# A change to a kernel

A Trainium2 kernel in raw Bass. Each change is traced through the code before it is run; then its result is given, and at the end why.

## The inputs

The reference program's inputs, by name, type and shape:

~~~text
L0_attn_inputs: float32 [2, 2048, 1024]
L0_attn_conv_w: float32 [3, 1024, 768]
L0_attn_conv_b: float32 [768]
L0_attn_wq: float32 [256, 16, 64]
L0_attn_bq: float32 [16, 64]
L0_attn_wk: float32 [256, 16, 64]
L0_attn_bk: float32 [16, 64]
L0_attn_wv: float32 [256, 16, 64]
L0_attn_bv: float32 [16, 64]
L0_attn_wo: float32 [16, 64, 256]
L0_attn_bo: float32 [256]
L0_attn_proj_w: float32 [256, 1024]
L0_attn_proj_b: float32 [1024]
L0_ffn_W_base: float32 [1024, 1024]
L0_ffn_b_base: float32 [1024]
L0_ffn_W_gate: float32 [8, 1024]
L0_ffn_W_thr: float32 [1, 1024]
L0_ffn_b_thr: float32 [1]
L0_ffn_A: float32 [8, 16, 1024]
L0_ffn_B: float32 [8, 1024, 16]
~~~

## The kernel

This version passes the check below. Parts that the changes do not touch are left out, as marked.

~~~python
import math
from collections import namedtuple
from contextlib import ExitStack
import numpy as np
import concourse.bass as bass
from concourse import mybir
F32 = mybir.dt.float32
F32R = mybir.dt.float32r
ALU = mybir.AluOpType
ACT = mybir.ActivationFunctionType
AX_X = mybir.AxisListType.X
P = 128
BATCH, SEQ, DM = 2, 2048, 1024
TOK = BATCH * SEQ
STAGES = 4
TAPS = 3
# ... lines 17 to 21 left out
ST = 512
NST = TOK // ST
ST_SEQ = SEQ // ST
BLK = ST // P
NBLK = TOK // P
CC = DM // P
CF = 3 * WB // P
# ... lines 29 to 31 left out
WCOLS = DM + ER + EXPERTS + 2
GATE0 = DM + ER
MAIN = 768
# ... lines 35 to 37 left out
BANKS = ((0, 384), (384, MAIN), (MAIN, WCOLS))
QUAD = 4
UT = 1024
UQ = UT // QUAD
NU = TOK // UT
CPG = 2
GRAN = CC // CPG
FP = CF // 2
CHUNK = 2 * 2 * CF * P
ARENA = CC * CHUNK
# ... lines 48 to 61 left out
class AttentionStart:
# ... lines 63 to 65 left out
    def __init__(self, ctx, nc):
        def sb(name, shape, dt):
            return ctx.enter_context(nc.sbuf_tensor(name, shape, dt))
        def sem(name):
            return ctx.enter_context(nc.semaphore(name))
        NW, TILE = self.NW, CF * ST
        self.banks = [ctx.enter_context(nc.psum_tensor(f"bank{chr(97 + i)}", [P, ST], F32)) for i in range(8)]
        self.arena = sb("weights", [P, ARENA], F32R)
# ... lines 74 to 86 left out
        self.w_hi, self.w_lo = sem("attn_w_hi"), sem("attn_w_lo")
# ... lines 88 to 90 left out
        self.stored = sem("stored")
        self.y_stored = [sem(f"conv_y_stored{i}") for i in range(2)]
        self.evac, self.fin_done = sem("conv_evacuated"), sem("conv_finished")
        self.base = (nc.sbuf_base + 31) // 32 * 32
# ... lines 95 to 99 left out
def conv_phase(ctx, nc, xT, conv_w, conv_b, convT, attn, attn_w, q_bias, k_bias, v_bias, o_bias):
    SW = 3
    U = SW * NU
# ... lines 103 to 107 left out
    WR = 3
# ... lines 109 to 111 left out
    def ce_index(j):
        if CE_FIRST[0] <= j < GRAN * NU:
            return j - CE_FIRST[0]
        if CE_FIRST[1] <= j < 2 * GRAN * NU:
            return j - CE_FIRST[1] + GRAN * (NU - 1)
        return None
# ... lines 118 to 120 left out
    def pieces(j):
        return [(u, p) for u in range(NU, U) for p in range(FP) if GRAN * u + 6 + p == j]
    def sem(name):
        return ctx.enter_context(nc.semaphore(name))
# ... lines 125 to 130 left out
    wraw = [a.rearrange("p (k n) -> p k n", k=TAPS)
# ... lines 132 to 138 left out
    HALF = 2 * 2 * UQ
    xraw = [xraws[:, i, :].rearrange("p (c r n) -> p c r n", c=CPG, r=QUAD) for i in range(2)]
    ce = [lbuf[:, i * HALF:(i + 1) * HALF].rearrange("p (k c n) -> p k c n", k=2, c=CPG) for i in range(2)]
# ... lines 142 to 153 left out
    w_loaded = [sem(f"conv_w_loaded{i}") for i in range(WR)]
    w_step, w_mix = sem("conv_w_summed"), sem("conv_w_mixed")
    w_hi, w_lo = sem("conv_w_hi"), sem("conv_w_lo")
    x_loaded = [sem(f"x_loaded{i}") for i in range(2)]
    t_loaded = [sem(f"planes_loaded{i}") for i in range(2)]
    x_step, x_mix, x_hi, x_lo = sem("x_step"), sem("x_mixed"), sem("x_hi"), sem("x_lo")
# ... lines 160 to 166 stand in the diff
    m_stored = [sem(f"conv_m_stored{i}") for i in range(M_COUNT)]
    sd_stored = [sem(f"conv_sd_stored{i}") for i in range(M_COUNT)]
    l_loaded = [sem(f"conv_l_loaded{i}") for i in range(2)]
    fin_step = sem("conv_finish_step")
    evac, fin_done = attn.evac, attn.fin_done
    y_stored = attn.y_stored
    stored = attn.stored
    def sync(sp):
# ... lines 175 to 180 stand in the diff
                sp.wait_ge(w_lo, n - WR + 1)
            if n < CC:
                sp.dma_start(wraw[n % WR][:, 0:TAPS:2, :],
# ... lines 184 to 189 stand in the diff
            sp.dma_start(ce_dram[q], ce[q % 2]).then_inc(ce_stored[q % 2], 16)
        def load_planes(j):
            q = ce_source(j)
            sp.wait_ge(x_lo, j - 1)
            sp.wait_ge(ce_stored[q % 2], 16 * (q // 2 + 1))
# ... lines 195 to 213 left out
        def store_y(u, p):
            e = FP * (u - 2 * NU) + p
            sp.wait_ge(fin_done, ST_E + e + 1)
            for h in range(2):
                sp.dma_start(convT[2 * n_of[u] + h][:, 2 * p:2 * p + 2, :],
                             Y[e % 2][:, :, h * ST:(h + 1) * ST]).then_inc(y_stored[e % 2], 16)
# ... lines 220 to 227 left out
        def load_first_tile():
            sp.wait_ge(attn.w_lo, attn.WV + 1)
# ... lines 230 to 234 left out
        def load_biases():
            for b, src in ((attn.bq, q_bias), (attn.bk, k_bias), (attn.bv, v_bias.partition_broadcast(P)),
                           (attn.bo, o_bias)):
                sp.dma_start(b[:], src).then_inc(attn.bias_loaded, 16)
        def store_masks():
            sp.wait_ge(attn.masks, MASK_STORES + 1)
# ... lines 241 to 247 stand in the diff
            load_x(j)
            for n in range(CPG * j, CPG * j + CPG):
                load_w(n)
# ... lines 251 to 294 left out
        load_l(U - 1, 1)
        store_y(U - 2, 2)
        load_attn_w(attn.WO)
# ... lines 298 to 305 stand in the diff
        pool.wait_ge(attn.zeroed, 3)
        for r in range(QUAD):
            rows = mask4[:, r, :].rearrange("p (k n) -> p k n", k=QUAD)
            nc.gpsimd.affine_select(out=rows, in_=rows, compare_op=ALU.is_ge, fill=MASKED, base=r,
# ... lines 310 to 313 left out
    def scalar(act):
        def wait_used(j):
            u, g = j // GRAN, j % GRAN
            if g == GRAN - 1:
                act.wait_ge(acc_done, FP * (u + 1))
# ... lines 319 to 325 left out
        def split_weights(n):
            s, c = n // CC, n % CC
            if s == 0:
                act.wait_ge(w_loaded[n % WR], 16 * (n // WR + 1))
            else:
# ... lines 331 to 339 stand in the diff
                if 0 < u <= NU:
                    act.wait_ge(m_stored[p], 16 * u)
                elif NU < u <= 2 * NU:
                    act.wait_ge(sd_stored[p], 16 * (u - NU))
                elif u > 2 * NU:
                    act.wait_ge(m_free, FP * (u - 2 * NU - 1) + p + 1)
                if e == ST_E:
                    act.wait_ge(bias_loaded, 16)
                for f in range(2):
                    bank = acc[2 * p + f]
                    if s == 0:
                        last = nc.scalar.activation(dst[:, f], bank[:], ACT.Copy)
                    elif s == 1:
                        nc.scalar.activation(dst[:, f, 0, :], bank[:, 0, :], ACT.Identity, scale=-1.0 / 6.0,
                                             bias=bias[:, 2 * p + f:2 * p + f + 1])
                        last = nc.scalar.activation(dst[:, f, 1, :], bank[:, 1, :], ACT.Copy, scale=-1.0 / 6.0)
                    else:
                        last = nc.scalar.activation(dst[:, f], bank[:], ACT.Copy, scale=1.0 / 24.0)
                last.then_inc(evac, 1)
                if s == 0:
                    act.wait_ge(evac, e + 1)
                    act.dma_start(m_dram[n_of[u], p], dst).then_inc(m_stored[p], 16)
        def split_attn(n, raw, loaded, count, after):
            act.wait_ge(loaded, count)
            wait_used(after - 1)
            nc.scalar.activation(attn.w[n][:, HI, :], raw, ACT.Copy).then_inc(attn.w_hi, 1)
        def split_first_x(c):
# ... lines 367 to 373 stand in the diff
        nc.scalar.activation(table[:, 1:2], table[:, 0:1], ACT.Copy)
        split_first_x(0)
        split_first_weights(0)
        split_first_weights(1)
        split_weights(1)
        split_first_x(1)
# ... lines 380 to 389 stand in the diff
                if 0 <= g < GRAN:
                    for n in range(CPG * g, CPG * g + CPG):
                        split_weights(CC * s + n)
        split_attn(attn.WV, craw[:, 0:attn.NW], attn.wv_loaded, 16, J - 3)
        split_attn(attn.WK, attn.stage, attn.stage_loaded, 16, J - 2)
        act.wait_ge(attn.c_loaded, 32)
# ... lines 396 to 403 stand in the diff
            op.then_inc(eng_sem, 1)
            steps[kind] += 1
            return steps[kind]
        def stt(out, a, scalar, b, op0=ALU.mult, op1=ALU.add):
            return nc.vector.scalar_tensor_tensor(out=out, in0=a, scalar=scalar, in1=b, op0=op0, op1=op1)
        def mix(j):
# ... lines 410 to 412 left out
            if s == 2:
                dve.wait_ge(t_loaded[j % 2], 16 * ((j - 2 * GRAN * NU) // 2 + 1))
                first = step(stt(t[:, 1], t[:, 2], -2.0, t[:, 0]), "x", x_step)
                dve.wait_ge(x_step, first)
# ... lines 417 to 419 left out
            src = xraw[j % 2]
            d = [src[:, :, r % QUAD, r // QUAD:r // QUAD + UQ] for r in range(6)]
            if s == 0:
                a = step(stt(t[:, 0], d[2], -5.0, d[4]), "x", x_step)
                b = step(stt(t[:, 1], d[3], -5.0, d[5]), "x", x_step)
# ... lines 425 to 436 stand in the diff
                dve.wait_ge(x_step, b)
                stt(t[:, 1], d[1], 4.0, t[:, 1]).then_inc(x_mix, 1)
            else:
# ... lines 440 to 445 stand in the diff
                                    ALU.subtract).then_inc(x_lo, 1)
        def mix_weights(n):
            r = wraw[n % WR]
            dve.wait_ge(w_loaded[n % WR], 16 * (n // WR + 1))
            if n < 2 * CC:
# ... lines 451 to 454 left out
                nc.vector.tensor_tensor(r[:, 2, :], r[:, 2, :], r[:, 1, :], ALU.subtract).then_inc(w_mix, 1)
# ... lines 456 to 473 left out
        def finish_second(u, p, halves=(0, 1)):
            e = FP * (u - 2 * NU) + p
            if 0 in halves:
                dve.wait_ge(evac, FP * u + p + 1)
                if e == 0:
                    dve.wait_ge(w_lo, SW * CC)
                elif e == 1:
                    dve.wait_ge(x_mix, 2 * GRAN * NU)
                else:
                    dve.wait_ge(y_stored[e % 2], 32 * (e // 2))
            a = m[p].rearrange("p f k (b j) -> p f k b j", j=MASK_ROWS)
            l = L[e % 2].rearrange("p i f k (b j) -> p i f k b j", j=MASK_ROWS)
            y = Y[e % 2].rearrange("p f (b k j) -> p f b k j", k=QUAD, j=MASK_ROWS)
            y = [y[:, :, :, k, :] for k in range(QUAD)]
            s, d, m0, m5 = l[:, 0, :, 0], l[:, 0, :, 1], l[:, 1, :, 0], l[:, 1, :, 1]
            if 0 in halves:
                y2 = step(nc.vector.tensor_tensor(y[2], a[:, :, 0], a[:, :, 1], ALU.add), "f", fin_step)
                nc.vector.tensor_tensor(y[1], a[:, :, 0], a[:, :, 1], ALU.subtract).then_inc(m_free, 1)
                dve.wait_ge(l_loaded[e % 2], 32 * (e // 2 + 1))
                dve.wait_ge(fin_step, y2)
                y0 = step(nc.vector.tensor_tensor(y[0], y[2], s, ALU.add), "f", fin_step)
                dve.wait_ge(m_free, e + 1)
                y3 = step(stt(y[3], y[1], 8.0, d), "f", fin_step)
                dve.wait_ge(fin_step, y3)
            if 1 in halves:
                stt(y[2], y[2], 4.0, s)
                stt(y[1], y[1], 2.0, d)
                nc.vector.tensor_tensor(y[0], y[0], m0, ALU.add)
                nc.vector.tensor_tensor(y[3], y[3], m5, ALU.add).then_inc(fin_done, 1)
        def finish(u, p):
            if u < 2 * NU:
                finish_first(u, p)
            else:
                finish_second(u, p)
# ... lines 508 to 531 left out
        def split_first_x(c):
            dve.wait_ge(first_hi if c == 0 else x_hi, 1)
            nc.vector.tensor_tensor(xs[:, 0, LO, :, c, :], T[:, 0, 0:2, c, :], xs[:, 0, HI, :, c, :].bitcast(F32),
                                    ALU.subtract).then_inc(first_lo if c == 0 else x_lo, 1)
        def split_first_weights(h):
            dve.wait_ge(first_w_hi if h == 0 else w_hi, 1)
            nc.vector.tensor_tensor(w[:, 0, LO, :, FIRST_COLS[h]], wraw[0][:, 0:TAPS:2, FIRST_COLS[h]],
                                    w[:, 0, HI, :, FIRST_COLS[h]].bitcast(F32),
                                    ALU.subtract).then_inc(first_w_lo if h == 0 else w_lo, 1)
# ... lines 541 to 545 left out
        split_weights(1)
# ... lines 547 to 553 stand in the diff
                finish(u, p)
# ... lines 555 to 563 left out
        finish(U - 2, 2)
        split_attn(attn.WK, attn.stage)
        for n, (a, b) in enumerate((attn.V, attn.K, attn.Q)):
# ... lines 567 to 574 stand in the diff
            u = j // GRAN
            for k in range(2):
                for i, (a, b) in enumerate(PASSES):
                    last = nc.tensor.matmul(acc[f][:, k, :], w[:, c, a, k, f * P:(f + 1) * P],
                                            xs[:, j % XS, b, k, c % CPG, :], start=(c == 0 and k == 0 and i == 0),
                                            stop=(c == CC - 1 and k == 1 and i == 2), skip_group_check=True)
            if c == CC - 1 and f % 2 == 1:
                last.then_inc(acc_done, 1)
            return last
# ... lines 584 to 589 stand in the diff
                chunks = range(CPG * g, CPG * g + CPG)
                if j > 0:
                    pe.wait_ge(x_lo, j + 1)
                if u % NU == 0 and g < GRAN - 1:
                    for c in chunks:
                        if j == 0:
                            pe.wait_ge(first_lo if c == 0 else x_lo, 1)
                        pe.wait_ge(first_w_lo if c == 0 and j == 0 else w_lo,
                                   1 if c == 0 and j == 0 else CC * (u // NU) + c + 1)
                        for f in range(CF):
                            if j == 0 and c == 0 and f == CF // 2:
                                pe.wait_ge(w_lo, 1)
# ... lines 602 to 615 left out
class FfnStart:
    LAST_TAILS = 2
    def __init__(self, ctx, nc, attn, proj_w, ffn_w, lora_b):
        def sem(name):
            return ctx.enter_context(nc.semaphore(name))
# ... lines 621 to 651 left out
        self.w_loaded = [sem(f"ffn_w_loaded{i}") for i in range(STAGES)]
        self.w_hi = sem("ffn_w_hi")
        self.w_lo = [sem(f"ffn_w_lo{n}") for n in range(len(self.weights))]
# ... lines 655 to 664 left out
        self.mv = small[:, 24:28].rearrange("p (k n) -> p k n", k=2)
        self.var_eps, self.rstd = small[:, 28:30], small[:, 30:32]
        self.minus_half, self.eps = small[:, 32:33], small[:, 33:34]
        self.consts = sem("ln_consts_ready")
        self.ln_step = [sem(f"ln{k + 1}_step") for k in range(2)]
        self.var_ready = [sem(f"ln{k + 1}_var_ready") for k in range(2)]
        self.rstd_ready = [sem(f"ln{k + 1}_rstd_ready") for k in range(2)]
# ... lines 672 to 675 left out
    LN_STEPS = 3
# ... lines 677 to 680 left out
    def split_low(self, eng, n):
        for dst, a, b in self.weights[n][1]:
            last = eng.tensor_tensor(dst[:, LO, :], self.stage[n % STAGES][:, a:b], dst[:, HI, :].bitcast(F32),
                                     ALU.subtract)
        return last
    def project_half(self, nc, i, par, h, bank):
        n = 0
        for kc in range(KC):
# ... lines 689 to 693 left out
    def add_half(self, nc, dve, i, par, h, bank, res):
# ... lines 695 to 697 left out
        cols = slice(h * ST, (h + 1) * ST)
        nc.vector.tensor_tensor(res[:, cols], bank[:], self.xt[:, par, cols], ALU.add).then_inc(self.res1_ready, 1)
    def ln_stats(self, nc, dve, i, k, src):
        step = self.ln_step[k]
        for h in range(2):
            nc.vector.bn_stats(self.stats[:, k, h, :], src[:, h * ST:(h + 1) * ST]).then_inc(step, 1)
        dve.wait_ge(step, self.LN_STEPS * i + 2)
        dve.sem_inc(self.stats_seen, 1)
        nc.vector.bn_aggr(self.mv[:, k, :], self.stats[:, k, :, :]).then_inc(step, 1)
# ... lines 707 to 717 left out
def attention_phase(ctx, nc, convT, attn, yT, ffn, x, y_blocks, proj_b):
    PAIRS = NST * HP
    def sem(name):
        return ctx.enter_context(nc.semaphore(name))
# ... lines 722 to 732 left out
    probsT = [attn.at(f"probs_T{i}", [P, 2, ST], F32, a) for i, a in enumerate((32768, 45376))]
    y = attn.out[:, 0:KC, :]
    ps_y = attn.banks[4:6]
    ps_s = (attn.banks[0], attn.banks[1]), (attn.banks[2], attn.banks[3])
# ... lines 737 to 744 stand in the diff
        return w[n][:, part, :].rearrange("p (k n) -> p k n", k=KC)[:, kc, cols]
    def wo(part, s, cols):
        return w[attn.WO][:, part, :].rearrange("p (k n) -> p k n", k=HP)[:, s, cols]
    w_hi, w_lo = attn.w_hi, attn.w_lo
    c_loaded, c_hi, c_lo = attn.c_loaded, attn.c_hi, attn.c_lo
    v_done, v_ready = sem("v_done"), sem("v_ready")
    qk_done = sem("qk_done")
    q_ready, k_ready = sem("q_ready"), sem("k_ready")
# ... lines 753 to 759 left out
    y_done, y_ready, stored = sem("attn_out_done"), sem("attn_out_ready"), attn.stored
# ... lines 761 to 767 left out
    def tiles(eng, tile):
        tile(0)
        with eng.Fori(1, NST - 1) as t:
            tile(t)
# ... lines 772 to 778 stand in the diff
        return pair(t, s) + BLK, s % BLK, slice(ST, 2 * ST) if s < BLK else slice(0, ST)
    def sync(sp):
        def load_conv(t):
            sp.wait_ge(c_lo, 3 * t)
            for h in range(2):
                part = slice(h * CF // 2, (h + 1) * CF // 2)
                sp.dma_start(craw[:, part, :], convT[t][:, part, :]).then_inc(c_loaded, 16)
# ... lines 786 to 794 stand in the diff
        sp.wait_ge(c_lo, 3 * NST)
        sp.wait_ge(stored, 16 * (MASK_STORES + 1))
# ... lines 797 to 800 left out
        for n, (src, _, cols) in enumerate(ffn.weights):
            if n == ffn.AFTER_V:
                store(NST - 2)
            if n >= STAGES:
                sp.wait_ge(ffn.w_lo[n - STAGES], 1)
            sp.dma_start(ffn.stage[n % STAGES][:, 0:cols], src).then_inc(ffn.w_loaded[n % STAGES], 16)
# ... lines 807 to 828 left out
    def scalar(act):
# ... lines 830 to 832 left out
        def kq_out(g, s, first=False):
# ... lines 834 to 838 left out
        def exp(g, s):
            for h in range(2):
                act.wait_ge(ntop_ready, 2 * g + h + 1)
                for i in range(h * BLK, (h + 1) * BLK):
                    last = nc.scalar.activation(probs[:, s % 2, i, :], probs[:, s % 2, i, :], ACT.Exp,
                                                bias=ntop[:, s % 2, i:i + 1], scale=SCORE_SCALE,
                                                accum_out=total[:, s % 2, i:i + 1])
            last.then_inc(exps, 1)
# ... lines 847 to 857 left out
        def split_ffn(n):
            act.wait_ge(ffn.w_loaded[n % STAGES], 16 * (n // STAGES + 1))
            if n >= ffn.AFTER_V:
                act.wait_ge(v_done, PAIRS)
            if n >= ffn.AFTER_QK:
                act.wait_ge(qk_done, 2 * PAIRS)
            if n >= ffn.AFTER_HEADS:
                act.wait_ge(o_done, PAIRS)
            if n >= ffn.AFTER_SCORES:
                act.wait_ge(s_done, 2 * PAIRS)
            ffn.split_high(nc, n, SCALING if n == 0 else 1.0).then_inc(ffn.w_hi, 1)
        def split_y():
            for i in range(2):
                act.wait_ge(ffn.y_loaded[i], 16)
                nc.scalar.activation(ffn.ys[:, i, HI, :, :], ffn.yr[:, i, :, :], ACT.Copy).then_inc(ffn.y_hi, 1)
        def last_steps(t):
            for m in (STEPS - 2, STEPS - 1):
# ... lines 875 to 884 left out
                else:
                    probsT_out(a, s)
                    split_ffn(5)
# ... lines 888 to 894 stand in the diff
                a, s = pair(t, 2 * m), 2 * m
                if is_last(t) and m == STEPS - 2:
# ... lines 897 to 903 left out
                if isinstance(t, int) and t == 0 and m == 0:
                    act.wait_ge(attn.fin_done, 2 * NU * FP - 1)
                heads_out(a, s)
                heads_out(a + 1, s + 1)
                if m == 1 and exists(t, HP):
                    act.wait_ge(c_loaded, 32 * (t + 2))
                    act.wait_ge(v_done, pair(t, BLK) + BLK)
# ... lines 911 to 919 left out
                if isinstance(t, int) and t == 0 and m == LAST_STEP:
# ... lines 921 to 942 stand in the diff
            dve.wait_ge(c_hi, 3 * t + 2)
            dve.wait_ge(c_lo, 3 * t + 1)
            nc.vector.tensor_tensor(cs[:, LO, a:b, :], craw[:, a:b, :], cs[:, HI, a:b, :].bitcast(F32),
                                    ALU.subtract).then_inc(c_lo, 1)
        def v_out(n, b, cols, bank):
            dve.wait_ge(v_done, n + 1)
            nc.vector.tensor_tensor(v[:, b, cols], bank[:], bv[:, cols], ALU.add).then_inc(v_ready, 1)
# ... lines 950 to 977 left out
        def split_ffn(n):
            dve.wait_ge(ffn.w_hi, n + 1)
            ffn.split_low(nc.vector, n).then_inc(ffn.w_lo[n], 1)
# ... lines 981 to 985 left out
        def split_y():
            for i in range(2):
                dve.wait_ge(ffn.y_hi, i + 1)
                nc.vector.tensor_tensor(ffn.ys[:, i, LO, :, :], ffn.yr[:, i, :, :],
                                        ffn.ys[:, i, HI, :, :].bitcast(F32), ALU.subtract).then_inc(ffn.y_lo, 1)
# ... lines 991 to 1011 left out
        def tile(t):
            for m in range(STEPS):
# ... lines 1014 to 1018 left out
                zero = isinstance(t, int) and t == 0 and m == 0
# ... lines 1020 to 1027 left out
                heads_out(a, s)
                heads_out(a + 1, s + 1)
# ... lines 1030 to 1060 stand in the diff
            for kc in range(KC):
                for a, c in PASSES:
                    last = nc.tensor.matmul(bank[:], cs[:, a, V[0] + kc, b * P:(b + 1) * P], wqkv(attn.WV, c, kc, cols),
                                            start=(i == 0), stop=(i == 5))
                    i += 1
            last.then_inc(v_done, 1)
# ... lines 1067 to 1080 left out
        def make_scores(g, s):
            pe.wait_ge(q_ready, g + 1)
            pe.wait_ge(k_ready, g + 1)
            for b in range(BLK):
                cols = slice(b * P, (b + 1) * P)
# ... lines 1086 to 1096 left out
        def weigh_v(g, s, groups):
# ... lines 1098 to 1100 left out
            for b in range(BLK):
                cols = slice(b * P, (b + 1) * P)
# ... lines 1103 to 1156 left out
        def tile(t):
            for m in range(STEPS):
                a, s = pair(t, 2 * m), 2 * m
                zero = isinstance(t, int) and t == 0
# ... lines 1161 to 1192 left out
        pe.wait_ge(w_lo, attn.WV + 1)
        pe.wait_ge(c_lo, 1)
        project_v(0, 0, slice(0, ST), FIRST_V[0])
        pe.wait_ge(w_lo, attn.WK + 1)
        pe.wait_ge(c_lo, 2)
        project(attn.WK, K, FIRST_KQ[0][0], 0)
        pe.wait_ge(w_lo, attn.WQ + 1)
# ... lines 1200 to 1218 stand in the diff
        pe.wait_ge(attn.masks, MASK_STORES + 1)
        tiles(pe, tile)
        last_step(NST - 1)
    return Phase(sync, gpsimd, scalar, vector, tensor)
def ffn_phase(ctx, nc, x, yT, attn, ffn, b_base, b_thr, out):
    def sem(name):
        return ctx.enter_context(nc.semaphore(name))
# ... lines 1226 to 1231 left out
    x1b = attn.at("x1_plus_bias", [P, 2, DM], F32, 8192)
    x1T = ffn.x1T
    res = attn.at("residual_sum", [P, 2, DM], F32, 16384)
    ot = attn.at("out_tile", [P, 2, DM], F32, 24576)
# ... lines 1236 to 1246 left out
    ps_f = [attn.banks[2:5], attn.banks[5:8]]
# ... lines 1248 to 1252 left out
    res2_ready = sem("res2_ready")
    x1b_ready = sem("x1b_ready")
    xT_done, xT_hi, xT_lo = sem("x1T_done"), sem("x1T_hi"), sem("x1T_lo")
    gate_done = sem("gate_done")
    base_done = sem("moe_done")
    hg_ready, ngm_ready, ge_ready = sem("h_gate_ready"), sem("gate_max_ready"), sem("gate_exp_ready")
# ... lines 1259 to 1267 stand in the diff
        with eng.Fori(2, NBLK // 2 - 2) as m:
            for par in range(2):
# ... lines 1270 to 1272 left out
    def last(n, d):
        return n is not None and n + d >= NBLK
    def sync(sp):
# ... lines 1276 to 1280 left out
        def store(i, par):
            sp.wait_ge(out_ready, i + 1)
            sp.dma_start(out[i], ot[:, par, :]).then_inc(stored[par], 16)
# ... lines 1284 to 1288 left out
        for b, src in ((bb[:], b_base), (bt[:, 0:1], b_thr)):
            sp.dma_start(b, src.partition_broadcast(P)).then_inc(bias_loaded, 16)
        sp.wait_ge(ffn.attn_stored, 16 * (MASK_STORES + NST))
# ... lines 1292 to 1300 stand in the diff
            nc.gpsimd.tensor_tensor(xt[:, par, :], xt[:, par, :], pb[:], ALU.add).then_inc(xb_ready, 1)
        def add_base_b(i, par, reuse):
            pool.wait_ge(x1_ready, i + 1)
            if reuse:
                pool.wait_ge(res2_ready, 3 * (i - 1))
            nc.gpsimd.tensor_tensor(x1b[:, par, :], x1[par][:], bb[:], ALU.add).then_inc(x1b_ready, 1)
# ... lines 1307 to 1322 left out
    def scalar(act):
        def split_y(i, par):
            act.wait_ge(y_loaded[par], 8 * (i - par) + 16)
            act.wait_ge(proj_done, 2 * (i - 1))
            nc.scalar.activation(ys[:, par, HI, :, :], yr[:, par, :, :], ACT.Copy).then_inc(y_hi, 1)
# ... lines 1328 to 1348 left out
        ffn.split_rest()
        act.wait_ge(bias_loaded, 32)
# ... lines 1351 to 1360 stand in the diff
                dve.wait_ge(x1b_ready, i - 1)
            ffn.ln_stats(nc, dve, i, 0, res[:, 0, :])
            if first:
                dve.wait_ge(ffn.w_hi, 11)
                ffn.split_low(nc.vector, 10).then_inc(ffn.w_lo[10], 1)
            ffn.ln_apply(nc, dve, i, 0, res[:, 0, :], x1[par][:], x1_ready)
        def second_sum(i, par):
            if not (isinstance(i, int) and i == 0):
                dve.wait_ge(out_ready, i)
            dve.wait_ge(x1b_ready, i + 1)
            dve.wait_ge(base_done, i + 1)
            for n, (a, b) in enumerate(BANKS):
                b = min(b, DM)
                nc.vector.tensor_tensor(res[:, 1, a:b], ps_f[par][n][:, 0:b - a], x1b[:, par, a:b],
                                        ALU.add).then_inc(res2_ready, 1)
            dve.wait_ge(res2_ready, 3 * i + 3)
            ffn.ln_stats(nc, dve, i, 1, res[:, 1, :])
        def second_norm(i, par, reuse):
# ... lines 1379 to 1384 stand in the diff
                                    ALU.subtract).then_inc(y_lo, 1)
        def gate(i, par):
            base = GATE_STEPS * i
            dve.wait_ge(gate_done, i + 1)
            nc.vector.tensor_copy(hg[:], ps_f[par][2][:, TAIL_DM:LAST]).then_inc(hg_ready, 1)
# ... lines 1390 to 1392 left out
            nc.vector.tensor_scalar(den[:, 1:2], den[:, 1:2], 1.0, 1.0 / MAX_THRESHOLD, ALU.add,
                                    ALU.mult).then_inc(gate_step, 1)
            dve.wait_ge(gate_step, base + 1)
            nc.vector.reciprocal(inv[:], den[:]).then_inc(gate_step, 1)
            dve.wait_ge(gate_step, base + 2)
# ... lines 1398 to 1418 left out
        def split_xT(i, par):
            for h in range(2):
                dve.wait_ge(xT_hi, 2 * i + h + 1)
                part = slice(4 * h, 4 * h + 4)
                nc.vector.tensor_tensor(x1T[:, par, LO, part, :], ps_a[h][:].rearrange("p (c n) -> p c n", c=4),
                                        x1T[:, par, HI, part, :].bitcast(F32), ALU.subtract).then_inc(xT_lo, 1)
        def window(i, par, n):
# ... lines 1426 to 1434 left out
            split_hT(i, par)
            if n != 0:
# ... lines 1437 to 1444 stand in the diff
            if not (isinstance(i, int) and i < 2):
# ... lines 1446 to 1448 left out
        def transpose_x1(i, par):
            pe.wait_ge(x1_ready, i + 1)
            for h in range(2):
                for c in range(4):
                    mm = nc.tensor.transpose(ps_a[h][:, c * P:(c + 1) * P],
                                             x1[par][:, (4 * h + c) * P:(4 * h + c + 1) * P], ident[:])
                mm.then_inc(xT_done, 1)
        def base(i, par, n, kcs):
            a0, b0 = BANKS[n]
            for kc in kcs:
                if n == 2 and isinstance(i, int) and i == 0:
                    pe.wait_ge(ffn.w_lo[ffn.AFTER_QK + kc], 1)
                for k, (a, b) in enumerate(PASSES):
                    weight = wt[kc][:, b, :] if n == 2 else wf[kc][:, b, a0:b0]
# ... lines 1463 to 1478 stand in the diff
            mm.then_inc(base_done, 1)
        def window(i, par, n):
# ... lines 1481 to 1495 stand in the diff
        transpose_x1(0, 0)
        ffn.project_half(nc, 1, 1, 1, ffn.banks_of_1[1])
        pe.wait_ge(ffn.y_ready, ffn.Y_COUNT)
        pe.wait_ge(ffn.w_lo[0], 1)
        windows(pe, window)
    return Phase(sync, gpsimd, scalar, vector, tensor)
def build(nc, ins, out):
    convT = nc.dram_tensor("convT_scratch", [NST, P, CF, ST], F32).ap()
    yT = nc.dram_tensor("yT_scratch", [P, KC, TOK], F32).ap()
    with ExitStack() as ctx:
        attn = AttentionStart(ctx, nc)
        ffn = FfnStart(ctx, nc, attn, ins["proj_w"], ins["ffn_w"], ins["lora_b"])
        with ExitStack() as both:
# ... lines 1509 to 1515 left out
            def _(sp):
# ... lines 1517 to 1520 left out
            def _(pool):
# ... lines 1522 to 1525 left out
            def _(act):
# ... lines 1527 to 1530 left out
            def _(dve):
# ... lines 1532 to 1535 left out
            def _(pe):
# ... lines 1537 to 1587 left out
~~~

## The check

Each version is built for the chip and then run in the instruction-level simulator with its race detector on. The run must end, and the outputs must be finite and agree with the reference within bounds. A version can fail by a data race, a semaphore race, a deadlock, NaN or inf, wrong values, a read of memory that it has not written, or a refusal by the build. The simulator fills memory that was never written with NaN and refuses most reads of bytes that still belong to an earlier tile.

## Change 1, to the kernel above

~~~diff
--- before.py
+++ after.py
@@ -160,7 +160,9 @@
     x_used = sem("x_used")
     first_loaded, first_mix = sem("first_x_loaded"), sem("first_x_mixed")
     first_hi, first_lo = sem("first_x_hi"), sem("first_x_lo")
-    first_w_hi, first_w_lo = sem("first_w_hi"), sem("first_w_lo")
+    first_w_loaded, first_w_hi, first_w_lo = sem("first_w_loaded"), sem("first_w_hi"), sem("first_w_lo")
+    WARM = 52
+    zeros, warm_ready = attn.arena[:, ARENA - UQ:ARENA], sem("warm_ready")
     FIRST_COLS = slice(0, CF * P // 2), slice(CF * P // 2, CF * P)
     ce_ready, ce_stored = sem("ce_ready"), [sem(f"ce_stored{i}") for i in range(2)]
     acc_done, m_free = sem("conv_acc_done"), sem("conv_m_free")
@@ -175,6 +177,8 @@
         def load_x(j):
             if j >= 2:
                 sp.wait_ge(x_mix, j - 1)
+                if ce_index(j - 2) is not None:
+                    sp.wait_ge(ce_ready, ce_index(j - 2) + 1)
             sp.dma_start(xraw[j % 2], xT[n_of[j // GRAN], j % GRAN]).then_inc(x_loaded[j % 2], 16)
         def load_w(n):
             if n >= WR:
@@ -184,6 +188,9 @@
                              conv_w[n % CC][:, 0:TAPS:2, :]).then_inc(w_loaded[n % WR], 16)
             else:
                 sp.dma_start(wraw[n % WR], conv_w[n % CC]).then_inc(w_loaded[n % WR], 16)
+        def load_first_w(h):
+            sp.dma_start(wraw[0][:, 0:TAPS:2, FIRST_COLS[h]],
+                         conv_w[0][:, 0:TAPS:2, FIRST_COLS[h]]).then_inc(first_w_loaded if h == 0 else w_loaded[0], 16)
         def store_ce(j):
             q = ce_index(j)
             sp.wait_ge(ce_ready, q + 1)
@@ -241,7 +248,8 @@
             for r in range(MASK_STORES):
                 sp.dma_start(attn.mask[r * MASK_ROWS:(r + 1) * MASK_ROWS, :], mask4[:, r, :]).then_inc(stored, 16)
         sp.dma_start(xraw[0][:, 0], xT[n_of[0], 0][:, 0]).then_inc(first_loaded, 16)
-        load_w(0)
+        load_first_w(0)
+        load_first_w(1)
         sp.dma_start(xraw[0][:, 1], xT[n_of[0], 0][:, 1]).then_inc(x_loaded[0], 16)
         load_w(1)
         for j in range(1, GRAN):
@@ -298,8 +306,9 @@
         load_l(U - 1, 2)
         store_y(U - 1, 0)
         store_y(U - 1, 1)
-        store_y(U - 1, 2)
+        attn.store_last_y = lambda: store_y(U - 1, 2)
     def gpsimd(pool):
+        nc.gpsimd.memset(zeros.bitcast(F32), 0.0).then_inc(warm_ready, 1)
         nc.gpsimd.memset(table, 0.0).then_inc(attn.zeroed, 1)
         nc.gpsimd.memset(mask4[:], 0.0).then_inc(attn.zeroed, 1)
         nc.gpsimd.memset(attn.ident[:], 0.0).then_inc(attn.zeroed, 1)
@@ -331,9 +340,9 @@
                 act.wait_ge(w_mix, n - CC + 1)
                 wait_used(GRAN * NU * s - GRAN + c // CPG)
             nc.scalar.activation(w[:, c, HI], wraw[n % WR][:, 0:TAPS:2, :], ACT.Copy).then_inc(w_hi, 1)
-        def evacuate(u):
+        def evacuate(u, pieces=range(FP)):
             s = u // NU
-            for p in range(FP):
+            for p in pieces:
                 e = FP * u + p
                 act.wait_ge(acc_done, e + 1)
                 dst = m[p]
@@ -367,7 +376,7 @@
             act.wait_ge(first_mix if c == 0 else x_mix, 1)
             nc.scalar.activation(xs[:, 0, HI, :, c, :], T[:, 0, 0:2, c, :], ACT.Copy).then_inc(first_hi if c == 0 else x_hi, 1)
         def split_first_weights(h):
-            act.wait_ge(w_loaded[0], 16)
+            act.wait_ge(first_w_loaded if h == 0 else w_loaded[0], 16)
             nc.scalar.activation(w[:, 0, HI, :, FIRST_COLS[h]], wraw[0][:, 0:TAPS:2, FIRST_COLS[h]],
                                  ACT.Copy).then_inc(first_w_hi if h == 0 else w_hi, 1)
         act.wait_ge(attn.zeroed, 1)
@@ -380,10 +389,14 @@
         for j in range(1, J):
             if j < GRAN:
                 split_weights(CPG * j)
+            if j == GRAN + 1:
+                evacuate(0, (0, 1))
             split_x(j)
             if j < GRAN:
                 split_weights(CPG * j + 1)
-            if j >= GRAN + 1 and j % GRAN == 1:
+            if j == GRAN + 1:
+                evacuate(0, (2,))
+            elif j > GRAN + 1 and j % GRAN == 1:
                 evacuate(j // GRAN - 1)
             for s in range(1, SW):
                 g = j - (GRAN * NU * s - 1)
@@ -396,8 +409,9 @@
         wait_used(J - 2)
         for a, b in (attn.V, attn.K, attn.Q):
             nc.scalar.activation(attn.cs[:, HI, a:b, :], attn.craw[:, a:b, :], ACT.Copy).then_inc(attn.c_hi, 1)
+        evacuate(U - 1, (0, 1))
         split_attn(attn.WQ, attn.stage, attn.stage_loaded, 32, J - 1)
-        evacuate(U - 1)
+        evacuate(U - 1, (2,))
     def vector(dve):
         steps = {"x": 0, "w": 0, "f": 0}
         def step(op, kind, eng_sem):
@@ -425,12 +439,6 @@
             else:
                 step(stt(t[:, 0], d[2], -4.0, d[4]), "x", x_step)
                 a = b = step(stt(t[:, 2], d[1], -4.0, d[3]), "x", x_step)
-            q = ce_index(j)
-            if q is not None:
-                if q >= 2:
-                    dve.wait_ge(ce_stored[q % 2], 16 * (q // 2))
-                nc.vector.tensor_tensor(ce[q % 2][:, 0], d[4], d[2], ALU.subtract)
-                nc.vector.tensor_tensor(ce[q % 2][:, 1], d[3], d[1], ALU.subtract).then_inc(ce_ready, 1)
             dve.wait_ge(x_step, a)
             if s == 0:
                 stt(t[:, 0], t[:, 0], 0.25, d[0])
@@ -440,6 +448,12 @@
                 c = step(nc.vector.tensor_tensor(t[:, 1], t[:, 0], t[:, 2], ALU.subtract), "x", x_step)
                 dve.wait_ge(x_step, c)
                 nc.vector.tensor_tensor(t[:, 0], t[:, 0], t[:, 2], ALU.add).then_inc(x_mix, 1)
+            q = ce_index(j)
+            if q is not None:
+                if q >= 2:
+                    dve.wait_ge(ce_stored[q % 2], 16 * (q // 2))
+                nc.vector.tensor_tensor(ce[q % 2][:, 0], d[4], d[2], ALU.subtract)
+                nc.vector.tensor_tensor(ce[q % 2][:, 1], d[3], d[1], ALU.subtract).then_inc(ce_ready, 1)
         def split_x(j):
             dve.wait_ge(x_hi, j + 1)
             nc.vector.tensor_tensor(xs[:, j % XS, LO], T[:, j % 2, 0:2], xs[:, j % XS, HI].bitcast(F32),
@@ -547,7 +561,7 @@
         split_first_x(1)
         mix(1)
         for j in range(1, J):
-            early = GRAN <= j < 2 * GRAN * NU - 1
+            early = GRAN < j < 2 * GRAN * NU - 1
             if early:
                 mix(j + 1)
             for u, p in pieces(j):
@@ -567,8 +581,8 @@
             dve.wait_ge(attn.c_hi, n + 1)
             nc.vector.tensor_tensor(attn.cs[:, LO, a:b, :], attn.craw[:, a:b, :],
                                     attn.cs[:, HI, a:b, :].bitcast(F32), ALU.subtract).then_inc(attn.c_lo, 1)
+        finish_second(U - 1, 0, (0,))
         split_attn(attn.WQ, attn.stage)
-        finish(U - 1, 0)
         attn.finish_conv = finish_second
     def tensor(pe):
         def products(j, c, f):
@@ -584,6 +598,9 @@
         def wait_bank(u, f):
             if u > 0 and f % 2 == 0:
                 pe.wait_ge(evac, FP * (u - 1) + f // 2 + 1)
+        pe.wait_ge(warm_ready, 1)
+        for _ in range(WARM):
+            nc.tensor.matmul(attn.banks[7][:, 0:UQ], zeros[:, 0:P], zeros, start=True, stop=True)
         for u in range(U):
             for g in range(GRAN):
                 j = GRAN * u + g
@@ -737,8 +754,8 @@
     ps_k, ps_q = (attn.banks[0], attn.banks[2]), (attn.banks[1], attn.banks[3])
     ps_t = (attn.banks[0], attn.banks[1]), (attn.banks[3], attn.banks[6])
     ps_o, ps_v = attn.banks[6:8], (attn.banks[2], attn.banks[7])
-    FIRST_KQ = {0: (attn.banks[7], attn.banks[0]), 1: (attn.banks[7], attn.banks[0]), 2: attn.banks[4:6]}
-    FIRST_V = (attn.banks[6], attn.banks[6], attn.banks[6], attn.banks[7])
+    FIRST_KQ = {0: (attn.banks[7], attn.banks[0]), 1: attn.banks[2:4], 2: (attn.banks[5], attn.banks[4])}
+    FIRST_V = (attn.banks[6], attn.banks[5], attn.banks[4], attn.banks[7])
     def rows(j):
         return slice(j * DH, (j + 1) * DH)
     def wqkv(n, part, kc, cols):
@@ -772,7 +789,7 @@
         tile(NST - 1)
     def is_last(t):
         return isinstance(t, int) and t == NST - 1
-    POOL_SHARE, AFTER_SCORES_SEEN, ROOT_AHEAD = range(1, 8), 4, 4
+    POOL_SHARE, AFTER_SCORES_SEEN, ROOT_AHEAD = (1, 2, 3, 4, 6, 7), 4, 6
     ffn.y_ready, ffn.Y_COUNT = y_ready, KC * NST
     first_res = ffn.xt[:, 0, :]
     def v_group(t, s):
@@ -786,9 +803,10 @@
         def store(t):
             sp.wait_ge(y_ready, KC * t + KC)
             sp.dma_start(yT[t], y).then_inc(stored, 16)
+        load_conv(1)
+        attn.store_last_y()
         for i in range(2):
             sp.wait_ge(attn.y_stored[i], 32 * NU * FP // 2)
-        load_conv(1)
         with sp.Fori(1, NST - 1) as t:
             store(t - 1)
             load_conv(t + 1)
@@ -888,7 +906,7 @@
                     probsT_out(a + 1, s + 1)
                     heads_out(a, s)
                     heads_out(a + 1, s + 1)
-                    for n in (6, 7, 8):
+                    for n in (6, 7):
                         split_ffn(n)
         def tile(t):
             for m in range(STEPS):
@@ -921,22 +939,22 @@
                     act.wait_ge(attn.fin_done, 2 * NU * FP)
                 if is_last(t) and m == 0:
                     split_ffn(0)
+                    split_y()
                 if is_last(t) and m == 1:
                     split_ffn(1)
                     split_ffn(2)
-                    split_y()
         act.wait_ge(attn.bias_loaded, 64)
         kq_out(0, 0, True)
         kq_out(1, 1, True)
         exp(0, 0)
+        exp(1, 1)
         kq_out(2, 2, True)
-        exp(1, 1)
         kq_out(3, 3)
         act.wait_ge(attn.stage_loaded, 48)
         nc.scalar.activation(w[attn.WO][:, HI, :], attn.stage, ACT.Copy).then_inc(w_hi, 1)
         tiles(act, tile)
         out(NST - 1)
-        ffn.split_rest = lambda: [split_ffn(n) for n in (9, 10)]
+        ffn.split_rest = lambda: [split_ffn(n) for n in (8, 9, 10)]
     def vector(dve):
         def split_k(t):
             a, b = K
@@ -1030,31 +1048,30 @@
                 if zero:
                     split_wo()
                 normalize(a + 2, (s + 2) % HP)
-                if zero:
-                    attn.finish_conv(3 * NU - 1, 2, (1,))
+                if isinstance(t, int) and t == 0 and m < 2:
+                    attn.finish_conv(3 * NU - 1, 2, (m,))
                 normalize(a + 3, (s + 3) % HP)
                 if m == 1 and exists(t, HP):
                     split_k(t + 1)
                 if is_last(t) and m == 0:
                     split_b()
-                if is_last(t) and m == 1:
                     split_y()
         dve.wait_ge(attn.bias_loaded, 64)
-        v_out(0, 0, slice(0, ST), FIRST_V[0])
-        attn.finish_conv(3 * NU - 1, 1)
-        v_out(1, 1, slice(0, ST), FIRST_V[1])
+        attn.finish_conv(3 * NU - 1, 0, (1,))
+        attn.finish_conv(3 * NU - 1, 1, (0,))
         dve.wait_ge(stored, 16 * MASK_STORES)
-        v_out(2, 2, slice(0, ST), FIRST_V[2])
         mask_max(0, 0)
         mask_max(1, 1)
-        v_out(3, 3, slice(0, ST), FIRST_V[3])
+        for n in range(BLK - 1):
+            v_out(n, n, slice(0, ST), FIRST_V[n])
         normalize(0, 0)
-        attn.finish_conv(3 * NU - 1, 2, (0,))
+        v_out(BLK - 1, BLK - 1, slice(0, ST), FIRST_V[BLK - 1])
+        attn.finish_conv(3 * NU - 1, 1, (1,))
         normalize(1, 1)
         tiles(dve, tile)
         dve.wait_ge(v_ready, PAIRS)
         ffn.ln_apply(nc, dve, 0, 0, first_res, ffn.first_x1[:], ffn.x1_ready)
-        split_ffn(8)
+        split_ffn(5)
     def tensor(pe):
         def project_v(n, b, cols, bank):
             i = 0
@@ -1200,19 +1217,15 @@
         pe.wait_ge(c_lo, 3)
         pe.wait_ge(attn.evac, FP * (3 * NU - 1) + 1)
         project(attn.WQ, Q, FIRST_KQ[0][1], 0)
-        pe.wait_ge(v_ready, 1)
-        project_v(1, 1, slice(0, ST), FIRST_V[1])
-        pe.wait_ge(k_ready, 1)
+        pe.wait_ge(attn.evac, FP * (3 * NU - 1) + 2)
         project(attn.WK, K, FIRST_KQ[1][0], 1)
-        pe.wait_ge(q_ready, 1)
         project(attn.WQ, Q, FIRST_KQ[1][1], 1)
-        pe.wait_ge(v_ready, 2)
-        project_v(2, 2, slice(0, ST), FIRST_V[2])
-        pe.wait_ge(attn.evac, FP * 3 * NU)
-        pe.wait_ge(q_ready, 2)
         make_scores(0, 0)
         make_scores(1, 1)
-        project_v(3, 3, slice(0, ST), FIRST_V[3])
+        pe.wait_ge(attn.evac, FP * 3 * NU)
+        for n in range(1, BLK):
+            project_v(n, n, slice(0, ST), FIRST_V[n])
+        pe.wait_ge(v_ready, 3)
         project(attn.WK, K, FIRST_KQ[2][0], 2)
         project(attn.WQ, Q, FIRST_KQ[2][1], 2)
         project_qk(3, 3)
@@ -1259,9 +1272,10 @@
     gate_step = sem("gate_step")
     hw_ready, hT_done = sem("h_weighted_ready"), sem("h_weighted_T_done")
     hT_hi, hT_lo = sem("h_weighted_T_hi"), sem("h_weighted_T_lo")
-    out_ready = sem("out_ready")
+    out_ready, last_ready = sem("out_ready"), sem("last_out_ready")
+    last_stored = sem("last_out_stored")
     stored = [sem(f"out_stored{i}") for i in range(2)]
-    GATE_STEPS = 7
+    GATE_STEPS, FIRST_SLABS = 7, 5
     def windows(eng, window):
         for i in range(4):
             window(i, i % 2, i)
@@ -1292,9 +1306,11 @@
         sp.wait_ge(x1_ready, 1)
         load(2, 0)
         windows(sp, window)
-        store(NBLK - 1, 1)
-        for par in range(2):
-            sp.wait_ge(stored[par], 16 * (NBLK // 2))
+        sp.wait_ge(last_ready, 1)
+        sp.dma_start(out[NBLK - 1][:, 0:ST], ot[:, 1, 0:ST]).then_inc(stored[1], 16)
+        sp.wait_ge(stored[0], 16 * (NBLK // 2))
+        sp.wait_ge(stored[1], 16 * (NBLK // 2))
+        sp.wait_ge(last_stored, 16)
     def gpsimd(pool):
         def add_proj_b(i, par):
             pool.wait_ge(x_loaded[par], 8 * (i - par) + 16)
@@ -1351,10 +1367,15 @@
         nc.scalar.mul(bt[:, 1:2], bt[:, 0:1], -1.0).then_inc(bt_ready, 1)
         act.wait_ge(bt_ready, 1)
         windows(act, window)
+        act.wait_ge(last_ready, 2)
+        act.dma_start(out[NBLK - 1][:, ST:DM], ot[:, 1, ST:DM]).then_inc(last_stored, 16)
     def vector(dve):
         def first_norm(i, par, reuse, banks=ps_a, first=False):
             for h in range(2):
                 ffn.add_half(nc, dve, i, par, h, banks[h], res[:, 0, :])
+            if first:
+                dve.wait_ge(ffn.w_hi, 9)
+                ffn.split_low(nc.vector, 8).then_inc(ffn.w_lo[8], 1)
             dve.wait_ge(res1_ready, 2 * i + 2)
             if reuse:
                 dve.wait_ge(xT_done, 2 * i - 2)
@@ -1379,6 +1400,29 @@
             if reuse:
                 dve.wait_ge(stored[par], 8 * (i - par))
             ffn.ln_apply(nc, dve, i, 1, res[:, 1, :], ot[:, par, :], out_ready)
+        def last_norm(i, par):
+            k, src = 1, res[:, 1, :]
+            step, first = ffn.ln_step[k], ffn.LN_STEPS * i
+            def add_bank(n):
+                a, b = BANKS[n][0], min(BANKS[n][1], DM)
+                nc.vector.tensor_tensor(src[:, a:b], ps_f[par][n][:, 0:b - a], x1b[:, par, a:b],
+                                        ALU.add).then_inc(res2_ready, 1)
+            dve.wait_ge(out_ready, i)
+            dve.wait_ge(x1b_ready, i + 1)
+            dve.wait_ge(base_done, i + 1)
+            add_bank(0)
+            add_bank(2)
+            dve.wait_ge(base_done, i + 2)
+            add_bank(1)
+            dve.wait_ge(res2_ready, 3 * i + 3)
+            ffn.ln_stats(nc, dve, i, k, src)
+            dve.wait_ge(stored[par], 8 * (i - par))
+            dve.wait_ge(step, first + ffn.LN_STEPS)
+            dve.wait_ge(ffn.rstd_ready[k], i + 1)
+            for h in range(2):
+                cols = slice(h * ST, (h + 1) * ST)
+                nc.vector.tensor_scalar(ot[:, par, cols], src[:, cols], ffn.mv[:, k, 0:1], ffn.rstd[:, k:k + 1],
+                                        ALU.subtract, ALU.mult).then_inc(last_ready, 1)
         def split_y(i, par):
             dve.wait_ge(y_hi, i + 1)
             nc.vector.tensor_tensor(ys[:, par, LO, :, :], yr[:, par, :, :], ys[:, par, HI, :, :].bitcast(F32),
@@ -1437,8 +1481,7 @@
                 second_norm(i - 1, 1 - par, n is None or n >= 3)
         split_xT(0, 0)
         windows(dve, window)
-        second_sum(NBLK - 1, 1)
-        second_norm(NBLK - 1, 1, True)
+        last_norm(NBLK - 1, 1)
     def tensor(pe):
         def project(i, par, banks=ps_a):
             pe.wait_ge(y_lo, i + 1)
@@ -1463,16 +1506,16 @@
                     mm = nc.tensor.matmul(ps_f[par][n][:, 0:b0 - a0], x1T[:, par, a, kc, :], weight,
                                           start=(kc == 0 and k == 0), stop=(n == 2 and kc == CC - 1 and k == 2),
                                           skip_group_check=True)
-            if n == 2:
+            if n == 2 and kc == CC - 1:
                 mm.then_inc(gate_done, 1)
         def transpose_h(i, par):
             pe.wait_ge(hw_ready, i + 1)
             nc.tensor.matmul(ps_f[par][0][:, HT0:HT0 + P], hw[:], ident[:], is_transpose=True, start=False,
                              stop=True, skip_group_check=True).then_inc(hT_done, 1)
-        def experts(i, par):
+        def experts(i, par, banks=range(len(BANKS))):
             pe.wait_ge(hT_lo, i + 1)
-            for n, (a0, b0) in enumerate(BANKS):
-                b0 = min(b0, DM)
+            for n in banks:
+                a0, b0 = BANKS[n][0], min(BANKS[n][1], DM)
                 for k, (a, b) in enumerate(PASSES):
                     mm = nc.tensor.matmul(ps_f[par][n][:, 0:b0 - a0], hT[:, a, :], wb[:, b, a0:b0],
                                           start=False, stop=(k == 2), skip_group_check=True)
@@ -1481,15 +1524,27 @@
             pe.wait_ge(xT_lo, 2 * i + 2)
             if n is None or n >= 2:
                 pe.wait_ge(res2_ready, 3 * (i - 1))
-            base(i, par, 2, range(CC))
             if n == 0:
+                base(i, par, 2, range(FIRST_SLABS))
                 pe.wait_ge(res1_ready, 4)
-            base(i, par, 0, range(CC))
-            if not last(n, 1):
-                transpose_x1(i + 1, 1 - par)
-            base(i, par, 1, range(CC // 2))
+                base(i, par, 0, range(FIRST_SLABS))
+                base(i, par, 2, range(FIRST_SLABS, CC))
+                base(i, par, 0, range(FIRST_SLABS, CC))
+            else:
+                base(i, par, 2, range(CC))
+                base(i, par, 0, range(CC))
+            if last(n, 1):
+                base(i, par, 1, range(CC // 4))
+                transpose_h(i, par)
+                base(i, par, 1, range(CC // 4, CC // 4 * 3))
+                experts(i, par, (0, 2))
+                base(i, par, 1, range(CC // 4 * 3, CC))
+                experts(i, par, (1,))
+                return
+            base(i, par, 1, range(CC // 4))
+            transpose_x1(i + 1, 1 - par)
             transpose_h(i, par)
-            base(i, par, 1, range(CC // 2, CC))
+            base(i, par, 1, range(CC // 4, CC))
             if not last(n, 2):
                 project(i + 2, par)
             experts(i, par)
~~~

### Trace

1. The hunks in order.
   - New semaphore `first_w_loaded`; `zeros` is the last UQ=256 columns of the arena; `WARM = 52`.
   - `load_x` gains a `ce_ready` wait. `load_first_w` splits chunk 0's load.
   - `store_y(U-1, 2)` becomes a closure called in the next phase. Pool memsets `zeros`.
   - `evacuate` takes pieces: unit 0 and unit U-1 go as (0,1) then (2).
   - The ce subtractions move behind `x_mix`. `early` starts at 5. `finish_second` is cut into more halves. PE gains warm matmuls on bank 7.
   - Attention: new `FIRST_KQ`/`FIRST_V` banks, Pool share without 5, `load_conv(1)` first, `split_y` and the FFN splits moved, prologues reordered.
   - FFN: `last_norm`, split last stores, `FIRST_SLABS`, `experts` by bank.

2. First weights. Half 0 raises `first_w_loaded` to 16, half 1 raises `w_loaded[0]` to 16. ScalarE waits on the matching one. `load_w(3)` expects 16*(3//3+1)=32 on `w_loaded[0]`, which still holds. It overwrites `wraw[0]` after `w_lo` 1, raised by DVE's second half, queued behind its first. Closed.

3. Does moving ce behind `x_mix` expose `xraw`? `load_x(j)` now waits `x_mix` j-1 and `ce_ready` of j-2, the exact slot reader. Deadlock? DVE's ce at q>=2 waits for `ce_stored` of q-2. Before, that wait stood in front of `x_mix`, so `load_x` already depended on the same store. No new cycle. `finish_second` with e=1 waits `x_mix` 32, but the ce reads are earlier on DVE, and DVE's own `x_step` wait in the next `mix` covers them. The direct waits for t[:,0] and t[:,1] (`x_step` a, b) remain.

4. Warm-up. Pool raises `warm_ready` after its memset; PE waits for 1. Output is bank 7, 256 fp32 columns, 1 KiB, `start=True`, outside the six accumulation banks as the later bank waits use them. K=128, M=128, N=256 is legal. Memset goes through an F32 view and writes zero. The Trainium skill does not say how float32r producers are checked.

5. Who next writes those arena bytes? With CF=6, CHUNK=3072 and ARENA=24576; the last 256 columns lie in chunk 7, LO, k=1. DVE writes them for weights 7. `split_weights(7)` on ScalarE waits only for `w_loaded[1]`, but it follows `split_x(3)` in its queue. If XS is 2 or 3, `split_x(3)` must await PE's use of x group 1 or 0, which follows the warm matmuls in PE order, and DVE's LO waits for `w_hi`. If XS were 4, no such edge is printed. XS and `split_x`'s wait are left out. The code writes `% XS` beside `% 2`, which suggests 3. Is the memset itself ahead of DVE's write? The same chain passes through `warm_ready`. It remains the riskiest access.

6. Evacuation. At j=5 ScalarE waits `acc_done` 1 and 2 before `split_x(5)`. PE raises both in unit 0 from x groups 0..3, already split. No cycle. `early` false at j=4 puts `mix(5)` after `split_x(4)`; the non-early branch is left out. For U-1, pieces 0 and 1 need `m_free` 7 and 8, raised by the first halves of unit U-2. Satisfied.

7. Second finish, e=9,10,11. DVE: e=9 half 0 before the WQ split; then e=9 half 1, e=10 half 0, e=10 half 1; in tile 0, e=11 half 0 at m=0 and half 1 at m=1. Half 0 ends after `fin_step` y3, so half 1 may start later. e=10 waits `y_stored[0]` 160, from e=0,2,4,6,8, whose last store is issued before WO. e=11 waits `y_stored[1]` 160, including e=9's store, issued once `fin_done` reaches 22, raised in the DVE prologue. ScalarE's wait for 23 at m=0 is met by e=10 there. The wait for 24 in `LAST_STEP` comes after m=1. No cycle.

8. `load_conv(1)` precedes the final Y store. It needs `c_lo` 3, already raised. Putting it first lets ScalarE pass `c_loaded` 64 at m=1 before e=11 ends. Could `craw` overlay Y? Tile 0 is loaded into `craw` and split while e=9..11 still need Y, so they must be disjoint. Is `convT[1]` complete? Each piece stores both halves h under one semaphore, and `convT[0]` is loaded by waits for that unit (waits left out). Whether another attention buffer written in tile 1 relied on `c_loaded` implying `y_stored` depends on left-out offsets.

9. PE prologue banks. Project 0 uses banks 7 and 0, with bank 0 after evac +1. Project 1 uses 2 and 3 after evac +2. `make_scores(0,0)` writes 0 and 1 after `q_ready`/`k_ready` 1; scores 1 write 2 and 3 after both reach 2. V 1, 2, 3 use 5, 4, 7 after evac 36; bank 7's K was read before `k_ready` 1. KQ 2 takes 5 and 4 after `v_ready` 3, which covers V 1 and 2. On DVE the masks need the scores and `stored` 16 * MASK_STORES, then V outs. ScalarE does exp 0, exp 1, kq 2. No reverse wait.

10. FFN weights. ScalarE still splits 0..10 in order, with 8 now in `split_rest`. Low parts: Pool has 1,2,3,4,6,7, DVE has 0 in `split_b`, 5 at its end, 8 and 10 in the first norm; 9 and Pool's loop are left out. Pool's 6 waits `w_hi` 7, independent of DVE's 5. Load 9 waits `w_lo[5]`, raised by DVE before it enters the norm. `base` for slabs 0..4 needs low parts up to 7; the `res1_ready` 4 wait comes from `add_half` before DVE waits `w_hi` 9. Slabs 5..7 need 8, 9, 10. No cycle. `gate_done` now fires only at kc=7, so once per block.

11. Tail, i=31. `experts(0,2)` raises `base_done` to 32, `experts(1)` to 33. DVE adds banks 0 and 2 after 32, while PE writes only bank 1; bank 1 after 33. `res2_ready` ends at 96=3*31+3. `stored[1]` is 240 before `ot` is overwritten, 256 at the end. The second half uses `last_stored` 16. `transpose_h` follows base 0's start, so its `start=False` meets cleared bits.

12. Nothing printed breaks. The riskiest new access is `zeros` in chunk 7, ordered by `split_x(3)` ahead of `split_weights(7)` if XS is at most 3; next is the loosened `y_stored` order. A pass is the likelier outcome, with a data race as the main alternative.

Verdict before the run: it passes the check (chance of passing: 66 in 100).

### Result

The version passed the check. It also gave the right result on a Trainium2 chip.

## Why change 1 passed

A near version failed with a data race:

~~~text
PsumBankConflict: PSUM bank conflict (core 0): DVE READ(banke) and the earlier PE WRITE(banke) both use PSUM bank 4, partitions 0-31, and nothing orders them: the earlier instruction is PE instruction #6651 and engine DVE is only synchronized with PE instructions through #6627.
Prior Instruction I-9643 :  PE Matmult out=[dt.float32@banke_set:[[512, 128], [1, 394]]] in=[dt.float32r@last_tail_weights_51_set+1024:[[2048, 128], [1, 394]], dt.float32r@weights_set+20352:[[24576, 128], [1, 128]]] start_tensor_calc=False stop_tensor_calc=True tile_size=(128, 128) tile_position=(0, 0)  update:S[gate_done]++1
[cut]
~~~

From that version to this one:

~~~diff
--- before.py
+++ after.py
@@ -1507,5 +1507,5 @@
                                           start=(kc == 0 and k == 0), stop=(n == 2 and kc == CC - 1 and k == 2),
                                           skip_group_check=True)
-            if n == 2:
+            if n == 2 and kc == CC - 1:
                 mm.then_inc(gate_done, 1)
         def transpose_h(i, par):
~~~

The easiest place to break is block 0's gate group. With `FIRST_SLABS` 5, `window` calls `base(i, par, 2, range(FIRST_SLABS))`, then `base(i, par, 0, range(FIRST_SLABS))`, then `base(i, par, 2, range(FIRST_SLABS, CC))`. Both bank-2 calls write `ps_f[0][2]`, which is `attn.banks[4]`, the message's `banke`. DVE's `gate` waits for `gate_done` i+1, 1 for block 0, and then reads that bank.

`if n == 2 and kc == CC - 1:` raises `gate_done` only after slab 7, once per block. The near version had `if n == 2:`, so slab 4 already met the wait.

The message fits exactly. DVE is ordered with PE only through #6627. The earlier write is #6651, which carries `gate_done` and covers 394 columns. After #6627, up to and including #6651, come 5×3 = 15 matmuls of `ps_f[0][0]` and 3×3 = 9 of `ps_f[0][2]`: 24 = 6651−6627. The message names no DVE instruction; the `tensor_copy` into `hg` is likely.

The deciding rule is the message's: two engines on one PSUM bank and quadrant need an order. The Trainium skill's PSUM page says the same, and adds that such a collision raises an error on the chip and mostly gives a reader wrong data. The near version on a chip: not run. Every gate after block 0 would also see a count one too high.

The trace in hindsight. Step 10 decided it: "`gate_done` now fires only at kc=7, so once per block" is true. It is one sentence, however; neither the bank 4 reader nor the count of 1 was followed, and step 12 ranked `zeros` as the riskiest access instead.

Step 8 is false in "split while e=9..11 still need Y": DVE issues all three `c_lo` raises before `finish_second(U - 1, 0, (0,))`, so disjointness does not follow.

Steps 4 to 8 and 10 leaned on left-out lines or values: `acc`, `XS`, the non-early branch, `LAST_STEP`, buffer offsets, weight 9's low part. The pass shows no race there in the simulator; the correct chip result shows only that this version ran right.

To carry over. When an accumulation loop that raises a semaphore at its end is split into several calls, check that the increment still fires once, after the last slab, and find the engine that reads the bank on that count.
